# First version of the gated cross-attention plus grouped-expert FFN kernel: two phases, hand-queued engines, rotating PSUM banks and split-precision matmuls

A Trainium2 kernel in raw Bass, reviewed for correctness before it was run.

## The reference

~~~python
import numpy as np
import jax
import jax.numpy as jnp
def _softmax(x, axis=-1):
    return jax.nn.softmax(x, axis=axis)
def _gelu(x):
    return jax.nn.gelu(x, approximate=True)
def _silu(x):
    return jax.nn.silu(x)
def _sigmoid(x):
    return jax.nn.sigmoid(x)
def _layernorm(x, axis=-1, eps=1e-05):
    m = jnp.mean(x, axis=axis, keepdims=True)
    v = jnp.var(x, axis=axis, keepdims=True)
    return (x - m) / jnp.sqrt(v + eps)
def _scatter_add(tgt, idx, src, axis=0):
    return tgt.at[idx].add(src)
def _segment_sum(src, seg, n):
    return jax.ops.segment_sum(src, seg, n)
kernel_name = 'mk_flamingo_gated_d1_seqx_r4_d8d570'
def setup_inputs(seed: int=0):
    np.random.seed(seed)
    _w = jnp.asarray
    def _rec_inputs():
        import jax
        import jax.numpy as jnp
        _rk = jax.random.key(seed)
        x = 7.22e-05 + 1 * jax.random.normal(jax.random.fold_in(_rk, 1), (32, 256, 256), jnp.float32)
        _lenS = 256 - jax.random.randint(jax.random.fold_in(_rk, 7), (32,), 0, max(1, 256 // 4) + 1, jnp.int32)
        _lenS2 = 77 - jax.random.randint(jax.random.fold_in(_rk, 8), (32,), 0, max(1, 77 // 4) + 1, jnp.int32)
        _ctx_1024P = jax.random.normal(jax.random.fold_in(_rk, 11), (32, 16, 256), jnp.float32)
        _ctx_1024c = jax.random.dirichlet(jax.random.fold_in(_rk, 511), 0.3 * jnp.ones((16,), jnp.float32), (32, 77))
        _ctx_1024t = jnp.einsum('bsk,bkd->bsd', _ctx_1024c, _ctx_1024P)
        _ctx_1024t = _ctx_1024t * jax.lax.rsqrt(jnp.mean(jnp.square(_ctx_1024t)) + 1e-12) * 0.953939
        ctx_1024 = 4.13588e-05 + 0.999923 * (_ctx_1024t + 0.3 * jax.random.normal(jax.random.fold_in(_rk, 611), (32, 77, 256), jnp.float32))
        _validS = jnp.arange(256)[None, :] < _lenS[:, None]
        _validS2 = jnp.arange(77)[None, :] < _lenS2[:, None]
        _causal = jnp.tril(jnp.ones((256, 256), dtype=bool))
        mask_BxS2_if0 = jnp.where(jnp.ones((32, 77), dtype=bool), 0, 1).astype(jnp.int32)
        _g = jax.random.normal(jax.random.fold_in(_rk, 9001), (2, 1), jnp.float32)
        _g = jnp.sign(_g) * jnp.maximum(jnp.abs(_g), 1.0) + (_g == 0) * 1.0
        g_xattn = _g[0]
        g_ffn = _g[1]
        return (x, ctx_1024, mask_BxS2_if0, g_xattn, g_ffn)
    x, ctx_1024, mask_BxS2_if0, g_xattn, g_ffn = _rec_inputs()
    def _L0_xattn_setup():
        import jax, jax.numpy as jnp
        import numpy as np
        HEAD_NUM = 16
        NEG_INF = float('-inf')
        key = jax.random.key(seed)
        ks = jax.random.split(key, 4)
        B, S, D = (4, 512, 256)
        q = jax.random.normal(ks[0], (B, S, D), dtype=jnp.float32)
        k = jax.random.normal(ks[1], (B, S, D), dtype=jnp.float32)
        v = jax.random.normal(ks[2], (B, S, D), dtype=jnp.float32)
        W = jax.random.normal(ks[3], (D, D), dtype=jnp.float32) / np.sqrt(D)
        b = jnp.zeros((D,), dtype=jnp.float32)
        mask = jnp.zeros((B, S), dtype=jnp.int32)
        return {'q': q, 'k': k, 'v': v, 'W': W, 'b': b, 'mask': mask}
    _L0_xattn_all = _L0_xattn_setup()
    _L0_xattn_in = {k: v for k, v in _L0_xattn_all.items() if k in ('W', 'b')}
    del _L0_xattn_all
    def _L0_ffn_setup():
        import jax, jax.numpy as jnp
        import numpy as np
        MODEL_DIM = 256
        HIDDEN = 512
        NUM_GROUPS = 2
        EXPERTS_PER_GP = 4
        NUM_EXPERTS = NUM_GROUPS * EXPERTS_PER_GP
        TOP_K = 2
        B, T = (2, 512)
        def _swiglu(x):
            a, b = jnp.split(x, 2, axis=-1)
            return jax.nn.silu(a) * b
        key = jax.random.key(seed)
        ks = jax.random.split(key, 7)
        s = 0.02
        return {'x': jax.random.normal(ks[0], (B, T, MODEL_DIM), jnp.float32), 'w_in': jax.random.normal(ks[1], (HIDDEN * 2, MODEL_DIM), jnp.float32) * s, 'w_out': jax.random.normal(ks[2], (MODEL_DIM, HIDDEN), jnp.float32) * s, 'w1': jax.random.normal(ks[3], (HIDDEN * 2, MODEL_DIM), jnp.float32) * s, 'w2': jax.random.normal(ks[4], (NUM_EXPERTS, MODEL_DIM, HIDDEN), jnp.float32) * s, 'wg': jax.random.normal(ks[5], (NUM_GROUPS, MODEL_DIM), jnp.float32) * s, 'we': jax.random.normal(ks[6], (NUM_EXPERTS, MODEL_DIM), jnp.float32) * s, 'gb': jnp.zeros((NUM_GROUPS,), jnp.float32), 'eb': jnp.zeros((NUM_EXPERTS,), jnp.float32)}
    _L0_ffn_all = _L0_ffn_setup()
    _L0_ffn_in = {k: v for k, v in _L0_ffn_all.items() if k in ('w_in', 'w_out', 'w1', 'w2', 'wg', 'we', 'gb', 'eb')}
    del _L0_ffn_all
    return {'x': x, 'ctx_1024': ctx_1024, 'mask_BxS2_if0': mask_BxS2_if0, 'g_xattn': g_xattn, 'g_ffn': g_ffn, 'L0_xattn_W': _L0_xattn_in['W'], 'L0_xattn_b': _L0_xattn_in['b'], 'L0_ffn_w_in': _L0_ffn_in['w_in'], 'L0_ffn_w_out': _L0_ffn_in['w_out'], 'L0_ffn_w1': _L0_ffn_in['w1'], 'L0_ffn_w2': _L0_ffn_in['w2'], 'L0_ffn_wg': _L0_ffn_in['wg'], 'L0_ffn_we': _L0_ffn_in['we'], 'L0_ffn_gb': _L0_ffn_in['gb'], 'L0_ffn_eb': _L0_ffn_in['eb']}
def reference(x, ctx_1024, mask_BxS2_if0, g_xattn, g_ffn, L0_xattn_W, L0_xattn_b, L0_ffn_w_in, L0_ffn_w_out, L0_ffn_w1, L0_ffn_w2, L0_ffn_wg, L0_ffn_we, L0_ffn_gb, L0_ffn_eb):
    import jax
    import jax.numpy as jnp
    def _L0_xattn_ref(q, k, v, W, b, mask):
        import jax, jax.numpy as jnp
        import numpy as np
        HEAD_NUM = 16
        NEG_INF = float('-inf')
        B, Sq, D = q.shape
        Sk = k.shape[1]
        H = HEAD_NUM
        dh = D // H
        qh = q.reshape(B, Sq, H, dh).transpose(0, 2, 1, 3)
        kh = k.reshape(B, Sk, H, dh).transpose(0, 2, 1, 3)
        vh = v.reshape(B, Sk, H, dh).transpose(0, 2, 1, 3)
        scores = jnp.einsum('bhqd,bhkd->bhqk', qh, kh) / jnp.sqrt(jnp.asarray(dh, q.dtype))
        pad = mask[:, None, None, :]
        causal = jnp.triu(jnp.ones((Sq, Sk), dtype=jnp.int32), k=1)[None, None]
        merged = jnp.where(causal == 1, causal, pad)
        scores = jnp.where(merged == 1, NEG_INF, scores)
        attn = jax.nn.softmax(scores, axis=-1)
        out = jnp.einsum('bhqk,bhkd->bhqd', attn, vh)
        out = out.transpose(0, 2, 1, 3).reshape(B, Sq, D)
        return out @ W.T + b
    def _L0_ffn_ref(x, w_in, w_out, w1, w2, wg, we, gb, eb):
        import jax, jax.numpy as jnp
        import numpy as np
        MODEL_DIM = 256
        HIDDEN = 512
        NUM_GROUPS = 2
        EXPERTS_PER_GP = 4
        NUM_EXPERTS = NUM_GROUPS * EXPERTS_PER_GP
        TOP_K = 2
        B, T = (2, 512)
        def _swiglu(x):
            a, b = jnp.split(x, 2, axis=-1)
            return jax.nn.silu(a) * b
        Bs, Ts, C = x.shape
        S = Bs * Ts
        flat = x.reshape(S, C)
        shared = _swiglu(flat @ w_in.T) @ w_out.T
        g_probs = jax.nn.softmax(flat @ wg.T + gb, axis=-1)
        g_idx = jnp.argmax(g_probs, axis=-1)
        e_logits = flat @ we.T + eb
        egid = jnp.arange(NUM_EXPERTS) // EXPERTS_PER_GP
        masked = jnp.where(g_idx[:, None] == egid[None, :], e_logits, -jnp.inf)
        e_probs = jax.nn.softmax(masked, axis=-1)
        g_prob = jnp.take_along_axis(g_probs, g_idx[:, None], axis=1)
        p_expert = e_probs * g_prob
        topv, topi = jax.lax.top_k(p_expert, TOP_K)
        w_se = jnp.zeros((S, NUM_EXPERTS), x.dtype).at[jnp.arange(S)[:, None], topi].add(topv)
        h = _swiglu(flat @ w1.T)
        routed = jnp.zeros_like(shared)
        for e in range(NUM_EXPERTS):
            routed = routed + h * w_se[:, e:e + 1] @ w2[e].T
        return (shared + routed).reshape(Bs, Ts, C)
    x = x + jnp.tanh(g_xattn[0]) * _L0_xattn_ref(_layernorm(x, axis=-1), ctx_1024, ctx_1024, L0_xattn_W, L0_xattn_b, mask_BxS2_if0)
    x = x + jnp.tanh(g_ffn[0]) * _L0_ffn_ref(_layernorm(x, axis=-1), L0_ffn_w_in, L0_ffn_w_out, L0_ffn_w1, L0_ffn_w2, L0_ffn_wg, L0_ffn_we, L0_ffn_gb, L0_ffn_eb)
    return x
_drawn_inputs = setup_inputs
def setup_inputs(seed=0):
    import zlib
    import numpy as np
    out = dict(_drawn_inputs(seed))
    spreads = {'L0_xattn_b': (0.0, 0.1), 'L0_ffn_gb': (0.0, 0.8), 'L0_ffn_eb': (0.0, 0.8)}
    factors = {'L0_ffn_w_in': 8.634,
     'L0_ffn_w1': 8.0,
     'L0_ffn_w2': 8.0,
     'L0_ffn_wg': 8.0,
     'L0_ffn_we': 8.0,
     'L0_ffn_w_out': 3.115}
    for name, (base, spread) in spreads.items():
        noise = np.random.default_rng([zlib.crc32(name.encode()), seed]).standard_normal(out[name].shape)
        drawn = base * np.exp(spread * noise) if base else spread * noise
        out[name] = jnp.asarray(drawn.astype(out[name].dtype))
    for name, factor in factors.items():
        out[name] = (out[name] * factor).astype(out[name].dtype)
    return out
~~~

## The kernel

A first version; none has passed the check yet.

The kernel computes the whole block on one core with explicit semaphores. Python code records closures per engine in `Queues` and emits them into a `Block` at the end. Phase 1 interleaves attention for batches 2c and 2c+1 with the shared FFN and router logits of the previous chunk, keeping `PA` and `PF` banks apart. Phase 2 computes the top-2 expert weights on the vector engine and adds the routed experts. Matmul operands are split into float32r high and low parts so that three products give nearly fp32 accuracy.

~~~python
from contextlib import ExitStack
import concourse.bass as bass
from concourse import mybir
F = mybir.dt.float32
R = mybir.dt.float32r
BF = mybir.dt.bfloat16
I32 = mybir.dt.int32
ALU = mybir.AluOpType
ACT = mybir.ActivationFunctionType
AX = mybir.AxisListType.X
P = 128
NB, S, D, K = 32, 256, 256, 77
H, DH = 16, 16
G = 2
KR = 100
HID = 512
NE = 8
EPS = 1e-5
NEG = -1e30
NEGP = -3e38
class Queues:
    def __init__(self, sems):
        self.sems = sems
        self.count = {}
        self.lists = {e: [] for e in ("pe", "act", "dve", "pool", "sp")}
    def op(self, eng, fn, *waits, mark=True):
        ev = None
        if mark:
            self.count[eng] = self.count.get(eng, 0) + 1
            ev = (eng, self.count[eng])
        self.lists[eng].append((waits, fn, eng if mark else None, 1))
        return ev
    def dma(self, eng, sem, fn, *waits):
        self.count[sem] = self.count.get(sem, 0) + 16
        self.lists[eng].append((waits, fn, sem, 16))
        return (sem, self.count[sem])
    def emit(self, eng, e):
        seen = {}
        for waits, fn, sem, inc in self.lists[eng]:
            for w in waits:
                if w is None:
                    continue
                name, value = w
                if seen.get(name, 0) < value:
                    e.wait_ge(self.sems[name], value)
                    seen[name] = value
            ins = fn(e)
            if sem is not None:
                ins.then_inc(self.sems[sem], inc)
        for name, value in self.count.items():
            if eng == "sp" and seen.get(name, 0) < value:
                e.wait_ge(self.sems[name], value)
class Banks:
    def __init__(self, tensors):
        self.t = tensors
        self.free = [[] for _ in tensors]
        self.n = 0
    def take(self):
        i = self.n % len(self.t)
        self.n += 1
        waits = self.free[i]
        self.free[i] = []
        return self.t[i], i, waits
    def release(self, i, *evs):
        self.free[i] = list(evs)
def build(nc, A, out):
    ctx = ExitStack()
    with ctx:
        names = ["pe", "act", "dve", "pool", "w0", "w1", "w2", "w3", "cst", "gl", "wst", "mk0", "mk1", "kf0", "kf1", "vf0", "vf1",
                 "kd0", "kd1", "x0", "x1", "x2", "xs0", "xs1", "mt0", "mt1", "yn0", "yn1", "yr0", "yr1",
                 "ly0", "ly1", "o0", "o1", "wa", "wb"]
        sems = {n: ctx.enter_context(nc.semaphore("s_" + n)) for n in names}
        q = Queues(sems)
        y = nc.dram_tensor("y_dram", (NB * S, 2 * D), F, kind="Internal").ap()
        banks = [ctx.enter_context(nc.psum_tensor(f"bank{i}", [P, 512], F)) for i in range(8)]
        PA = Banks(banks[0:4])
        PF = Banks(banks[4:8])
        def sbs(c):
            def sb(name, shape, dt=F):
                return c.enter_context(nc.sbuf_tensor(name, shape, dt))
            return sb
        sb = sbs(ctx)
        ident = sb("ident", [P, P])
        LG = sb("LG", [P, 64, 10])
        gx = sb("gx", [P, 2])
        tg = sb("tg", [P, 3])
        ones8 = sb("ones8", [P, 2])
        ph1 = ExitStack()
        sb = sbs(ph1)
        identb = sb("identb", [P, P], BF)
        caus = sb("caus", [P, K])
        mhalf = sb("mhalf", [P, 2])
        mkT = sb("mkT", [K, NB], I32)
        pbias = sb("pbias", [K, NB])
        brow = sb("brow", [P, D])
        lbias = sb("lbias", [10, 1])
        winh = sb("winh", [P, 2, 1024], R)
        winl = sb("winl", [P, 2, 1024], R)
        woh = sb("woh", [P, 4, D], R)
        wol = sb("wol", [P, 4, D], R)
        wth = sb("wth", [P, 2, D], R)
        wtl = sb("wtl", [P, 2, D], R)
        wgf = sb("wgf", [P, 2, 10])
        wgh = sb("wgh", [P, 2, P], R)
        wgl = sb("wgl", [P, 2, P], R)
        mk = sb("mk", [P, 2, G, K], I32)
        rmf = sb("rmf", [P, K])
        rmb = sb("rmb", [P, 2, 2, K], BF)
        kf = sb("kf", [P, 2 * G, K])
        khi = sb("khi", [P, 2 * G, K], R)
        klo = sb("klo", [P, 2 * G, K], R)
        vf = sb("vf", [K, G, D])
        Vau = sb("Vau", [K, 2, G, H, 32])
        Kst = sb("Kst", [KR, 2, G, H, K], R)
        Kbd = sb("Kbd", [P, 2, G, H, K], R)
        xt = sb("xt", [P, 2, 2, D])
        xb = sb("xb", [P, 2, 2, D])
        st = sb("st", [P, 2, 2, 6])
        mv = sb("mv", [P, 2, 2, 2])
        ve = sb("ve", [P, 2, 2])
        rs = sb("rs", [P, 2, 2])
        xn = sb("xn", [P, 2, D])
        xTh = sb("xTh", [P, 2, 2, S], R)
        xTl = sb("xTl", [P, 2, 2, S], R)
        Xs = sb("Xs", [KR, 2, 8, S], R)
        mx = sb("mx", [P, 2, 2, H])
        mneg = sb("mneg", [P, 2, 2, H])
        mcat = sb("mcat", [P, 2, 2, 4, 8], R)
        mT = sb("mT", [32, 2, S], R)
        Pt = sb("Pt", [P, H, S])
        OT = sb("OT", [P, 4, S])
        rden = sb("rden", [P, 2, H])
        att = sb("att", [P, 2, H, DH])
        aTh = sb("aTh", [P, 2, S], R)
        aTl = sb("aTl", [P, 2, S], R)
        x1 = sb("x1", [P, 4, 2, D])
        xn2 = sb("xn2", [P, 2, D])
        x2h = sb("x2h", [P, 2, 2, 512], R)
        x2l = sb("x2l", [P, 2, 2, 512], R)
        tt = sb("tt", [P, 512])
        gf = sb("gf", [P, 2, 512])
        gh = sb("gh", [P, 4, 512], R)
        gl = sb("gl", [P, 4, 512], R)
        res = sb("res", [P, 2, 2, D])
        lgT = sb("lgT", [10, 512])
        c_id0 = q.op("pool", lambda e: e.memset(ident[:, :], 0.0))
        c_cz = q.op("pool", lambda e: e.memset(caus[:, :], 0.0))
        c_id = q.op("pool", lambda e: e.affine_select(out=ident[:, :], in_=ident[:, :], compare_op=ALU.not_equal,
                    fill=1.0, base=0, pattern=[[-1, P]], channel_multiplier=1), c_id0)
        c_ca = q.op("pool", lambda e: e.affine_select(out=caus[:, :], in_=caus[:, :], compare_op=ALU.is_ge,
                    fill=NEG, base=0, pattern=[[-1, K]], channel_multiplier=1), c_cz)
        c_idb = q.op("dve", lambda e: e.tensor_copy(identb[:, :], ident[:, :]), c_id)
        c_mh = q.op("pool", lambda e: e.memset(mhalf[:, :], -0.5))
        c_kb0 = q.op("dve", lambda e: e.memset(Kbd[:, :, :, :, :].bitcast(F), 0.0))
        c_ks0 = q.op("dve", lambda e: e.memset(Kst[0:96, :, :, :, :].bitcast(F), 0.0))
        c_ks1 = q.op("pool", lambda e: e.memset(Kst[96:KR, :, :, :, :].bitcast(F), 1.0))
        kp = Kst[96:KR, :, :, :, :].rearrange("r s g (p j) k -> r (s g p) j k", j=2)
        for j, rows in ((0, (1, 3)), (1, (0, 2))):
            for r in rows:
                c_ks1 = q.op("pool", lambda e, j=j, r=r: e.affine_select(
                    out=kp[:, :, j, :], in_=kp[:, :, j, :].bitcast(F), compare_op=ALU.not_equal, fill=0.0,
                    base=-r, pattern=[[0, 2 * G * 8], [0, K]], channel_multiplier=1), c_ks1)
        c_va = q.op("dve", lambda e: e.memset(Vau[:, :, :, :, :], 0.0))
        c_va1 = q.op("dve", lambda e: e.memset(Vau[:, :, :, :, 16:17], 1.0), c_va)
        c_wg0 = q.op("dve", lambda e: e.memset(wgh[:, :, :].bitcast(F), 0.0))
        c_wg1 = q.op("dve", lambda e: e.memset(wgl[:, :, :].bitcast(F), 0.0))
        d_c = q.dma("sp", "cst", lambda e: e.dma_start(mkT[:, :], A["maskT"]))
        d_c = q.dma("sp", "cst", lambda e: e.dma_start(brow[:, :], A["L0_xattn_b"].partition_broadcast(P)))
        d_c = q.dma("sp", "cst", lambda e: e.dma_start(gx[:, 0:1], A["g_xattn"].partition_broadcast(P)))
        d_c = q.dma("sp", "cst", lambda e: e.dma_start(gx[:, 1:2], A["g_ffn"].partition_broadcast(P)))
        d_c = q.dma("sp", "cst", lambda e: e.dma_start(lbias[0:2, :], A["L0_ffn_gb"].rearrange("(n a) -> n a", a=1)))
        d_c = q.dma("sp", "cst", lambda e: e.dma_start(lbias[2:10, :], A["L0_ffn_eb"].rearrange("(n a) -> n a", a=1)))
        d_c = q.dma("sp", "cst", lambda e: e.dma_start(wgf[:, :, 0:2], A["wgT"].rearrange("(c p) n -> p c n", p=P)))
        d_c = q.dma("sp", "cst", lambda e: e.dma_start(wgf[:, :, 2:10], A["weT"].rearrange("(c p) n -> p c n", p=P)))
        stage = Pt[:, :, :].rearrange("p h s -> p (h s)")
        d_w0 = q.dma("sp", "w0", lambda e: e.dma_start(
            stage[:, 0:2048].rearrange("p (c n) -> p c n", c=2), A["winT"].rearrange("(c p) n -> p c n", p=P)))
        d_w1 = q.dma("sp", "w1", lambda e: e.dma_start(
            stage[:, 2048:3072].rearrange("p (c n) -> p c n", c=4), A["woutT"].rearrange("(c p) n -> p c n", p=P)))
        d_w2 = q.dma("sp", "w2", lambda e: e.dma_start(
            stage[:, 3072:3584].rearrange("p (c n) -> p c n", c=2), A["WT"].rearrange("(c p) n -> p c n", p=P)))
        def split(src, hi, lo, *w):
            a = q.op("act", lambda e: e.activation(hi, src, ACT.Copy), *w)
            return q.op("dve", lambda e: e.tensor_tensor(lo, src, hi.bitcast(F), ALU.subtract), a, *w), a
        c_tg = q.op("act", lambda e: e.activation(tg[:, 0:2], gx[:, :], ACT.Tanh), d_c)
        c_tgh = q.op("dve", lambda e: e.tensor_scalar(tg[:, 2:3], tg[:, 1:2], 0.5, None, ALU.mult), c_tg)
        c_b = q.op("dve", lambda e: e.tensor_scalar(brow[:, :], brow[:, :], tg[:, 0:1], None, ALU.mult), c_tg, d_c)
        c_pb = q.op("dve", lambda e: e.tensor_scalar(pbias[:, :], mkT[:, :], 1.0, NEGP, ALU.is_equal, ALU.mult), d_c)
        w_g, _ = split(wgf[:, :, :], wgh[:, :, 0:10], wgl[:, :, 0:10], d_c, c_wg0, c_wg1)
        w_t, _ = split(stage[:, 3072:3584].rearrange("p (c n) -> p c n", c=2), wth[:, :, :], wtl[:, :, :], d_w2)
        w_in, _ = split(stage[:, 0:2048].rearrange("p (c n) -> p c n", c=2), winh[:, :, :], winl[:, :, :], d_w0)
        w_out, _ = split(stage[:, 2048:3072].rearrange("p (c n) -> p c n", c=4), woh[:, :, :], wol[:, :, :], d_w1)
        Pt_free = [w_out]
        E = {}
        def kv(gi):
            s = gi % 2
            b0 = gi * G
            old = [E.get(("pv", b0 - 2 * G + i)) for i in range(G)] + [E.get(("mm", b0 - 2 * G + i)) for i in range(G)]
            olds = [E.get(("sT", b0 - 2 * G + i)) for i in range(G)]
            d = q.dma("sp", f"mk{s}", lambda e: e.dma_start(
                mk[:, s, :, :], A["mask_BxS2_if0"][b0:b0 + G, :].partition_broadcast(P)),
                *[E.get(("rm", b0 - 2 * G + i)) for i in range(G)])
            E["mk", gi] = d
            dk = q.dma("sp", f"kf{s}", lambda e: e.dma_start(
                kf[:, :, :], A["ctxT"][b0:b0 + G].rearrange("b (c p) k -> p (b c) k", p=P)), E.get(("ks", gi - 1)))
            dv = q.dma("sp", f"vf{s}", lambda e: e.dma_start(
                vf[:, :, :], A["ctx_1024"][b0:b0 + G].rearrange("b k d -> k b d")), E.get(("vau", gi - 1)))
            E["vau", gi] = q.op("pool", lambda e: e.tensor_copy(
                Vau[:, s, :, :, 0:16], vf[:, :, :].rearrange("k g (h d) -> k g h d", h=H)), dv, c_va1, *old)
            prev = E.get(("kd", gi - 1))
            a = q.op("act", lambda e: e.activation(khi[:, :, :], kf[:, :, :], ACT.Copy), dk, prev)
            l = q.op("dve", lambda e: e.tensor_tensor(klo[:, :, :], kf[:, :, :], khi[:, :, :].bitcast(F),
                                                      ALU.subtract), a, dk, prev)
            E["ks", gi] = l
            for hh in range(8):
                src = slice(16 * hh, 16 * hh + 16)
                for r, t in enumerate((khi, klo, khi)):
                    o = 32 * r + 16 * (hh % 2)
                    dst = Kst[o:o + 16, s, :, :, :].rearrange("p g (c m) k -> p (g c) m k", m=8)[:, :, hh, :]
                    dd = q.dma("sp", f"kd{s}", lambda e, dst=dst, t=t, src=src: e.dma_start(dst.bitcast(F), t[src, :, :].bitcast(F)),
                               l, a, c_ks0, *old, *olds)
                dst = Kbd[src, s, :, :, :].rearrange("p g (c m) k -> p (g c) m k", m=8)[:, :, hh, :]
                dd = q.dma("sp", f"kd{s}", lambda e, dst=dst, src=src: e.dma_start(dst.bitcast(F), khi[src, :, :].bitcast(F)),
                           a, c_kb0, *old)
            E["kd", gi] = dd
        def load_x(b):
            E["x", b] = q.dma("sp", f"x{b % 2}", lambda e: e.dma_start(
                xt[:, b % 2, :, :], A["x"][b].rearrange("(t p) d -> p t d", p=P)), E.get(("xb", b - 2)), E.get(("xn", b - 2)))
        def norm(src, dst, k, w, wdst):
            for t in range(2):
                a = q.op("dve", lambda e, t=t: e.bn_stats(st[:, k, t, :], src[:, t, :]), *w)
            for t in range(2):
                a = q.op("dve", lambda e, t=t: e.bn_aggr(mv[:, k, t, :], st[:, k, t, :]), a)
            a = q.op("dve", lambda e: e.tensor_scalar(ve[:, k, :], mv[:, k, :, 1], EPS, None, ALU.add), a)
            r = q.op("pool", lambda e: e.tensor_tensor(rs[:, k, :], ve[:, k, :], mhalf[:, :], ALU.pow), a, c_mh)
            for t in range(2):
                a = q.op("dve", lambda e, t=t: e.tensor_scalar(
                    dst[:, t, :], src[:, t, :], mv[:, k, t, 0:1], rs[:, k, t:t + 1], ALU.subtract, ALU.mult),
                    r, *wdst)
            return a
        def transposed(src, dh, dl, w, wdst):
            bk, i, free = PA.take()
            v = bk[:, :].rearrange("p (c t) -> p c t", c=2)
            for t in range(2):
                for c in range(2):
                    last = t == 1 and c == 1
                    m = q.op("pe", lambda e, t=t, c=c: e.transpose(
                        v[:, c, t * P:(t + 1) * P], src[:, t, c * P:(c + 1) * P], ident[:, :]),
                        c_id, *w, *free, mark=last)
            h = q.op("act", lambda e: e.activation(dh, v, ACT.Copy), m, *wdst)
            l = q.op("dve", lambda e: e.tensor_tensor(dl, v, dh.bitcast(F), ALU.subtract), h, m, *wdst)
            PA.release(i, l, h)
            return h, l, m
        def s1(b):
            s = b % 2
            src = xt[:, b % 2, :, :]
            n = norm(src, xn[:, :, :], 0, [E["x", b]], [E.get(("xnT", b - 1))])
            E["xn", b] = n
            E["xb", b] = q.op("pool", lambda e: e.tensor_tensor(
                xb[:, s, :, :], src, brow[:, :].unsqueeze(1).broadcast_to([P, 2, D]), ALU.add),
                E["x", b], c_b, E.get(("x1", b - 2)))
            yield
            h, l, m = transposed(xn[:, :, :], xTh[:, s, :, :], xTl[:, s, :, :], [n],
                                 [E.get(("xs", b - 2)), E.get(("mm", b - 2))])
            E["xnT", b] = m
            E["xTh", b] = h
            for pp in range(4):
                src_ = slice(32 * pp, 32 * pp + 32)
                for r, t in enumerate((xTh, xTh, xTl)):
                    dst = Xs[32 * r:32 * r + 32, s, :, :].rearrange("p (c m) t -> p c m t", m=4)[:, :, pp, :]
                    d = q.dma("sp", f"xs{s}", lambda e, dst=dst, t=t, src_=src_: e.dma_start(dst.bitcast(F), t[src_, s, :, :].bitcast(F)),
                              h, l, E.get(("sT", b - 2)))
            E["xs", b] = d
            yield
        def s2(b):
            s, gi, g = b % 2, b // G, b % G
            ks = gi % 2
            pm = q.op("dve", lambda e: e.tensor_scalar(rmf[:, :], mk[:, ks, g, :], 1.0, NEG, ALU.is_equal, ALU.mult),
                      E["mk", gi], E.get(("rm", b - 1)))
            a = q.op("dve", lambda e: e.tensor_copy(rmb[:, s, 1, :], rmf[:, :]), pm, E.get(("mm", b - 2)))
            a = q.op("dve", lambda e: e.tensor_tensor(rmb[:, s, 0, :], rmf[:, :], caus[:, :], ALU.add), pm, c_ca,
                     E.get(("mm", b - 2)))
            E["rm", b] = a
            for t in range(2):
                for f in range(4):
                    bk, i, free = PA.take()
                    o = bk[:, 0:4 * K].rearrange("p (h k) -> p h k", h=4)
                    q.op("pe", lambda e, o=o, t=t, f=f: e.matmul(
                        o, xTh[:, s, f // 2, t * P:(t + 1) * P],
                        Kbd[:, ks, g, 4 * f:4 * f + 4, :], start=True, stop=False),
                        E["xTh", b], E["kd", gi], *free, mark=False)
                    m = q.op("pe", lambda e, o=o, t=t: e.matmul(
                        o, identb[:, :], rmb[:, s, t, :].unsqueeze(1).broadcast_to([P, 4, K]),
                        start=False, stop=True), c_idb, a)
                    r = q.op("dve", lambda e, o=o, t=t, f=f: e.reduce_max(
                        mx[:, s, t, 4 * f:4 * f + 4], o, AX), m)
                    PA.release(i, r)
                yield
            E["mm", b] = m
            n = q.op("dve", lambda e: e.tensor_scalar(mneg[:, s, :, :], mx[:, s, :, :], -1.0, None, ALU.mult), r)
            v = mneg[:, s, :, :].rearrange("p t (m j) -> p t j m", j=2)
            hi = q.op("dve", lambda e: e.tensor_copy(mcat[:, s, :, 0:2, :], v), n, E.get(("mT", b - 2)))
            lo = q.op("dve", lambda e: e.tensor_tensor(mcat[:, s, :, 2:4, :], v, mcat[:, s, :, 0:2, :].bitcast(F),
                                                       ALU.subtract), hi)
            bk, i, free = PA.take()
            for t in range(2):
                m = q.op("pe", lambda e, t=t: e.transpose(
                    bk[0:32, t * P:(t + 1) * P],
                    mcat[:, s, t, :, :].rearrange("p a m -> p (a m)").bitcast(F), ident[:, :]), lo, *free, mark=t == 1)
            E["mT", b] = m
            c = q.op("act", lambda e: e.activation(mT[:, s, :], bk[0:32, 0:S], ACT.Copy), m, E.get(("md", b - 2)))
            PA.release(i, c)
            for k in range(4):
                d = q.dma("sp", f"mt{s}", lambda e, k=k: e.dma_start(
                    Xs[96 + k:97 + k, s, :, :].bitcast(F), mT[8 * k:8 * k + 8, s, :].bitcast(F)), c, E.get(("sT", b - 2)))
            E["md", b] = d
            yield
        def s3(b):
            s, gi, g = b % 2, b // G, b % G
            ks = gi % 2
            for p in range(8):
                bk, i, free = PA.take()
                for j in range(2):
                    m = q.op("pe", lambda e, p=p, j=j, bk=bk: e.matmul(
                        bk[0:K, j * S:(j + 1) * S], Kst[:, ks, g, 2 * p + j, :], Xs[:, s, p, :],
                        start=True, stop=True), E["xs", b], E["md", b], E["kd", gi], c_ks1, *free, mark=j == 1)
                x = q.op("act", lambda e, p=p, bk=bk: e.activation(
                    Pt[0:K, 2 * p:2 * p + 2, :], bk[0:K, :].rearrange("k (j t) -> k j t", j=2), ACT.Exp,
                    bias=pbias[:, b:b + 1], scale=0.25), m, c_pb, E.get(("pv", b - 1)), *Pt_free)
                PA.release(i, x)
                if p % 2 == 1:
                    v = Pt[0:K, 2 * p - 2:2 * p + 2, 0:K]
                    E["P", b, p // 2] = q.op("pool", lambda e, v=v: e.affine_select(
                        out=v, in_=v, compare_op=ALU.is_ge, fill=0.0, base=0,
                        pattern=[[0, 4], [1, K]], channel_multiplier=-1), x)
                    yield
            E["sT", b] = m
            for f in range(2):
                bk, i, free = PA.take()
                for gg in range(2):
                    for j in range(4):
                        h = 8 * f + 4 * gg + j
                        m = q.op("pe", lambda e, h=h, j=j, gg=gg, bk=bk: e.matmul(
                            bk[32 * j:32 * j + 32, gg * S:(gg + 1) * S], Vau[:, ks, g, h, :], Pt[0:K, h, :],
                            start=True, stop=True), E["P", b, h // 4], E["vau", gi], *free, mark=gg == 1 and j == 3)
                c = q.op("act", lambda e, f=f, bk=bk: e.activation(
                    OT[:, 2 * f:2 * f + 2, :], bk[:, :].rearrange("p (a t) -> p a t", a=2), ACT.Copy),
                    m, E.get(("oT", b - 1)))
                PA.release(i, c)
                yield
            E["pv", b] = m
            for t in range(2):
                bk, i, free = PA.take()
                for gq in range(4):
                    m = q.op("pe", lambda e, gq=gq, t=t, bk=bk: e.transpose(
                        bk[:, gq * P:(gq + 1) * P], OT[:, gq, t * P:(t + 1) * P], ident[:, :]),
                        c, *free, mark=gq == 3)
                v = bk[:, :].rearrange("p (h d) -> p h d", h=H)
                r = q.op("dve", lambda e, t=t, v=v: e.reciprocal(rden[:, t, :], v[:, :, 16]), m,
                         E.get(("att", b - 1)))
                a = q.op("dve", lambda e, t=t, v=v: e.tensor_tensor(
                    att[:, t, :, :], v[:, :, 0:16], rden[:, t, :].unsqueeze(2).broadcast_to([P, H, DH]), ALU.mult),
                    r, E.get(("attT", b - 1)))
                PA.release(i, a)
            E["att", b] = a
            E["oT", b] = m
            yield
        def s4(b):
            s = b % 2
            h, l, m = transposed(att[:, :, :, :].rearrange("p t h d -> p t (h d)"), aTh[:, :, :], aTl[:, :, :],
                                 [E["att", b]], [E.get(("pj", b - 1))])
            E["attT", b] = m
            yield
            bk, i, free = PA.take()
            v = bk[:, :].rearrange("p (t n) -> p t n", t=2)
            for t in range(2):
                n = 0
                for c in range(2):
                    for x, w in ((aTh, wth), (aTh, wtl), (aTl, wth)):
                        m = q.op("pe", lambda e, t=t, c=c, x=x, w=w, n=n: e.matmul(
                            v[:, t, :], x[:, c, t * P:(t + 1) * P], w[:, c, :], start=n == 0, stop=n == 5),
                            h, l, w_t, *free, mark=t == 1 and n == 5)
                        n += 1
            E["pj", b] = m
            a = q.op("dve", lambda e: e.scalar_tensor_tensor(
                x1[:, b % 4, :, :], v, tg[:, 0:1], xb[:, s, :, :], ALU.mult, ALU.add), m, E["xb", b],
                E.get(("res", b - 4)), E.get(("n2", b - 4)))
            E["x1", b] = a
            PA.release(i, a)
            yield
            n = norm(x1[:, b % 4, :, :], xn2[:, :, :], 1, [a], [E.get(("yn", b - 1)), E.get(("x2T", b - 1))])
            E["n2", b] = n
            E["yn", b] = q.dma("sp", f"yn{s}", lambda e: e.dma_start(
                y[b * S:(b + 1) * S, 0:D].rearrange("(t p) d -> p t d", p=P), xn2[:, :, :]), n)
            c = b // 2
            o = (b % 2) * S
            h, l, m = transposed(xn2[:, :, :], x2h[:, c % 2, :, o:o + S], x2l[:, c % 2, :, o:o + S], [n],
                                 [E.get(("hid", c - 2)), E.get(("lgm", c - 2))])
            E["x2T", b] = m
            E["x2h", b], E["x2l", b] = h, l
            yield
        def ffn1(c):
            s = c % 2
            ready = [E[k, b] for k in ("x2h", "x2l") for b in (2 * c, 2 * c + 1)]
            bk, i, free = PF.take()
            n = 0
            for cc in range(2):
                for w, x in ((wgh, x2h), (wgh, x2l), (wgl, x2h)):
                    m = q.op("pe", lambda e, cc=cc, w=w, x=x, n=n: e.matmul(
                        bk[:, :], w[:, cc, :], x[:, s, cc, :], start=n == 0, stop=n == 5),
                        w_g, *ready, *free, mark=n == 5)
                    n += 1
            E["lgm", c] = m
            a = q.op("act", lambda e: e.activation(lgT[:, :], bk[0:10, :], ACT.Identity, bias=lbias[:, 0:1]), m, d_c,
                     E.get(("lgt", c - 1)))
            PF.release(i, a)
            yield
            for fc in range(4):
                (ba, ia, fa), (bb, ib, fb) = PF.take(), PF.take()
                for bk, free, off in ((ba, fa, fc * P), (bb, fb, 512 + fc * P)):
                    n = 0
                    for cc in range(2):
                        for w, x in ((winh, x2h), (winh, x2l), (winl, x2h)):
                            m = q.op("pe", lambda e, cc=cc, w=w, x=x, n=n, off=off, bk=bk: e.matmul(
                                bk[:, :], w[:, cc, off:off + P], x[:, s, cc, :], start=n == 0, stop=n == 5),
                                w_in, *free, mark=n == 5)
                            n += 1
                    if bk is ba:
                        ma = m
                g2 = fc % 2
                t_ = q.op("act", lambda e, ba=ba: e.activation(tt[:, :], ba[:, :], ACT.Tanh, scale=0.5), ma,
                          E.get("gf"))
                u_ = q.op("dve", lambda e, ba=ba: e.scalar_tensor_tensor(
                    tt[:, :], tt[:, :], 1.0, ba[:, :], ALU.add, ALU.mult), t_)
                f_ = q.op("dve", lambda e, bb=bb, g2=g2: e.tensor_tensor(gf[:, g2, :], tt[:, :], bb[:, :], ALU.mult),
                          u_, m, E.get(("glo", g2)))
                E["gf"] = f_
                PF.release(ia, u_, t_)
                PF.release(ib, f_)
                h_ = q.op("act", lambda e, fc=fc, g2=g2: e.activation(gh[:, fc, :], gf[:, g2, :], ACT.Copy), f_,
                          E.get(("so", c - 1)))
                l_ = q.op("pool", lambda e, fc=fc, g2=g2: e.tensor_tensor(
                    gl[:, fc, :], gf[:, g2, :], gh[:, fc, :].bitcast(F), ALU.subtract), h_, E.get(("so", c - 1)))
                E["glo", g2] = l_
                yield
            E["hid", c] = m
            bk, i, free = PF.take()
            for t in range(4):
                m = q.op("pe", lambda e, t=t, bk=bk: e.transpose(
                    bk[:, 16 * t:16 * t + 10], lgT[:, t * P:(t + 1) * P], ident[0:10, 0:10]), a, *free, mark=t == 3)
            E["lgt", c] = m
            cp = q.op("dve", lambda e, bk=bk: e.tensor_copy(
                LG[:, 4 * c:4 * c + 4, :], bk[:, 0:64].rearrange("p (t n) -> p t n", t=4)[:, :, 0:10]), m)
            E["LG", c] = cp
            PF.release(i, cp)
            yield
            for hb in range(2):
                b = 2 * c + hb
                bk, i, free = PF.take()
                v = bk[:, :].rearrange("p (t n) -> p t n", t=2)
                for t in range(2):
                    o = hb * S + t * P
                    n = 0
                    for fc in range(4):
                        for x, w in ((gh, woh), (gh, wol), (gl, woh)):
                            m = q.op("pe", lambda e, t=t, fc=fc, x=x, w=w, n=n, o=o, v=v: e.matmul(
                                v[:, t, :], x[:, fc, o:o + P], w[:, fc, :], start=n == 0, stop=n == 11),
                                w_out, l_, *free, mark=t == 1 and n == 11)
                            n += 1
                r = q.op("dve", lambda e, hb=hb, b=b, v=v: e.scalar_tensor_tensor(
                    res[:, hb, :, :], v, tg[:, 2:3], x1[:, b % 4, :, :], ALU.mult, ALU.add), m, E["x1", b],
                    E.get(("yr", b - 2)))
                E["res", b] = r
                PF.release(i, r)
                E["yr", b] = q.dma("sp", f"yr{hb}", lambda e, hb=hb, b=b: e.dma_start(
                    y[b * S:(b + 1) * S, D:2 * D].rearrange("(t p) d -> p t d", p=P), res[:, hb, :, :]), r)
                yield
            E["so", c] = m
        def front(b):
            for g_ in (s1(b), s2(b), s3(b), s4(b)):
                yield from g_
        def mix(gens):
            gens = list(gens)
            while gens:
                for g_ in list(gens):
                    if next(g_, "end") == "end":
                        gens.remove(g_)
        kv(0)
        load_x(0)
        load_x(1)
        chunks = NB // 2
        for c in range(chunks + 1):
            gens = []
            if c < chunks:
                if c + 1 < chunks:
                    kv(c + 1)
                def two(c=c):
                    for b in (2 * c, 2 * c + 1):
                        yield from front(b)
                        if b + 2 < NB:
                            load_x(b + 2)
                gens.append(two())
            if c > 0:
                gens.append(ffn1(c - 1))
            mix(gens)
        end1 = [(n, v) for n, v in q.count.items()]
        ph1.close()
        ph2 = ExitStack()
        sb = sbs(ph2)
        w1h = sb("w1h", [P, 2, 1024], R)
        w1l = sb("w1l", [P, 2, 1024], R)
        w2h = sb("w2h", [P, 4, NE, D], R)
        w2l = sb("w2l", [P, 4, NE, D], R)
        wst = sb("wst", [P, 2, 2048])
        yt = sb("yt", [P, 2, 4, 512])
        z2h = sb("z2h", [P, 2, 512], R)
        z2l = sb("z2l", [P, 2, 512], R)
        tt2 = sb("tt2", [P, 512])
        uu2 = sb("uu2", [P, 512])
        gf2 = sb("gf2", [P, 2, 512])
        gh2 = sb("gh2", [P, 4, 512], R)
        gl2 = sb("gl2", [P, 4, 512], R)
        ot = sb("ot", [P, 2, 4, D])
        W8 = sb("W8", [P, 64, NE])
        T1 = sb("T1", [P, 24, 64])
        T8 = sb("T8", [P, 3, 64, NE])
        PB = Banks(banks)
        parts = [("w1", 0)] + [("w2", f) for f in range(4)]
        for n, (kind, f) in enumerate(parts):
            s = n % 2
            if kind == "w1":
                src = A["w1T"].rearrange("(c p) n -> p c n", p=P)
                dst = wst[:, s, :].rearrange("p (c n) -> p c n", c=2)
                hi, lo = w1h[:, :, :], w1l[:, :, :]
            else:
                src = A["w2T"][:, f * P:(f + 1) * P, :].rearrange("e p n -> p e n")
                dst = wst[:, s, :].rearrange("p (c n) -> p c n", c=NE)
                hi, lo = w2h[:, f, :, :], w2l[:, f, :, :]
            d = q.dma("sp", "wa" if s == 0 else "wb", lambda e, src=src, dst=dst: e.dma_start(dst, src),
                      *(end1 if n < 2 else [E["wsp", n - 2]]))
            l, a = split(dst, hi, lo, d, *end1)
            E["wsp", n] = l
        w_all = l
        nt = 64
        l2 = LG[:, :, 0:2]
        l8 = LG[:, :, 2:10].rearrange("p t (g k) -> p t g k", g=2)
        chain = [None]
        def v(fn, *w):
            chain[0] = q.op("dve", fn, chain[0], *w)
            return chain[0]
        def T(i):
            return T1[:, 2 * i:2 * i + 2, :].rearrange("p g t -> p t g")
        ge = T8[:, 0, :, :].rearrange("p t (g k) -> p t g k", g=2)
        wn = T8[:, 1, :, :].rearrange("p t (g k) -> p t g k", g=2)
        w8 = W8[:, :, :].rearrange("p t (g k) -> p t g k", g=2)
        v(lambda e: e.tensor_tensor(T1[:, 22, :], l2[:, :, 1], l2[:, :, 0], ALU.is_gt), *end1)
        v(lambda e: e.tensor_tensor(T1[:, 23, :], l2[:, :, 1], l2[:, :, 0], ALU.subtract))
        v(lambda e: e.scalar_tensor_tensor(T1[:, 21, :], T1[:, 23, :], -1.0, T1[:, 23, :], ALU.mult, ALU.min))
        a = q.op("act", lambda e: e.activation(T1[:, 20, :], T1[:, 21, :], ACT.Exp), chain[0])
        v(lambda e: e.tensor_scalar(T1[:, 20, :], T1[:, 20, :], 1.0, None, ALU.add), a)
        v(lambda e: e.tensor_copy(T(9)[:, :, 1], T1[:, 22, :]))
        v(lambda e: e.tensor_scalar(T(9)[:, :, 0], T1[:, 22, :], -1.0, 1.0, ALU.mult, ALU.add))
        v(lambda e: e.tensor_reduce(T(0), l8, AX, ALU.max))
        v(lambda e: e.tensor_tensor(ge, l8, T(0).unsqueeze(3).broadcast_to([P, nt, 2, 4]), ALU.subtract))
        a = q.op("act", lambda e: e.activation(ge, ge, ACT.Exp), chain[0])
        v(lambda e: e.tensor_reduce(T(1), ge, AX, ALU.add), a)
        v(lambda e: e.tensor_tensor(T(1), T(1), T1[:, 20, :].unsqueeze(2).broadcast_to([P, nt, 2]), ALU.mult))
        v(lambda e: e.reciprocal(T(1), T(1)))
        v(lambda e: e.tensor_tensor(T(1), T(1), T(9), ALU.mult))
        v(lambda e: e.tensor_scalar(T(1), T(1), tg[:, 2:3], None, ALU.mult))
        pair = {}
        for n, (i, j) in enumerate([(0, 1), (0, 2), (0, 3), (1, 2), (1, 3), (2, 3)]):
            pair[i, j] = T(2 + n)
            v(lambda e, i=i, j=j: e.tensor_tensor(pair[i, j], l8[:, :, :, i], l8[:, :, :, j], ALU.is_ge))
        for k in range(4):
            first = True
            for (i, j), c_ in pair.items():
                if k not in (i, j):
                    continue
                if first:
                    if i == k:
                        v(lambda e, k=k, c_=c_: e.tensor_copy(wn[:, :, :, k], c_))
                    else:
                        v(lambda e, k=k, c_=c_: e.tensor_scalar(wn[:, :, :, k], c_, -1.0, 1.0, ALU.mult, ALU.add))
                    first = False
                elif i == k:
                    v(lambda e, k=k, c_=c_: e.tensor_tensor(wn[:, :, :, k], wn[:, :, :, k], c_, ALU.add))
                else:
                    v(lambda e, k=k, c_=c_: e.scalar_tensor_tensor(wn[:, :, :, k], wn[:, :, :, k], 1.0, c_, ALU.add,
                                                                   ALU.subtract))
        v(lambda e: e.tensor_scalar(wn, wn, 2.0, None, ALU.is_ge))
        v(lambda e: e.tensor_tensor(wn, wn, ge, ALU.mult))
        routed = v(lambda e: e.tensor_tensor(w8, wn, T(1).unsqueeze(3).broadcast_to([P, nt, 2, 4]), ALU.mult))
        def load_y(c):
            E["y", c] = q.dma("sp", f"ly{c % 2}", lambda e: e.dma_start(
                yt[:, c % 2, :, :], y[c * 512:(c + 1) * 512, :].rearrange("(t p) d -> p t d", p=P)),
                *end1, E.get(("acc", c - 2)), E.get(("z", c - 2)))
        def ffn2(c):
            s = c % 2
            for t2 in range(2):
                bk, i, free = PB.take()
                vv = bk[:, :].rearrange("p (c t) -> p c t", c=2)
                for t in range(2):
                    for cc in range(2):
                        m = q.op("pe", lambda e, t=t, cc=cc, vv=vv, t2=t2: e.transpose(
                            vv[:, cc, t * P:(t + 1) * P], yt[:, s, 2 * t2 + t, cc * P:(cc + 1) * P], ident[:, :]),
                            E["y", c], *free, mark=t == 1 and cc == 1)
                dh, dl = z2h[:, :, t2 * S:(t2 + 1) * S], z2l[:, :, t2 * S:(t2 + 1) * S]
                h = q.op("act", lambda e, dh=dh, vv=vv: e.activation(dh, vv, ACT.Copy), m, E.get(("hid2", c - 1)), *end1)
                l = q.op("dve", lambda e, dh=dh, dl=dl, vv=vv: e.tensor_tensor(dl, vv, dh.bitcast(F), ALU.subtract), h)
                PB.release(i, l, h)
            E["z", c] = m
            for fc in range(4):
                (ba, ia, fa), (bb, ib, fb) = PB.take(), PB.take()
                for bk, free, off in ((ba, fa, fc * P), (bb, fb, 512 + fc * P)):
                    n = 0
                    for cc in range(2):
                        for w, x in ((w1h, z2h), (w1h, z2l), (w1l, z2h)):
                            m = q.op("pe", lambda e, cc=cc, w=w, x=x, n=n, off=off, bk=bk: e.matmul(
                                bk[:, :], w[:, cc, off:off + P], x[:, cc, :], start=n == 0, stop=n == 5),
                                w_all, h, l, *free, mark=n == 5)
                            n += 1
                    if bk is ba:
                        ma = m
                g2 = fc % 2
                t_ = q.op("act", lambda e, ba=ba: e.activation(tt2[:, :], ba[:, :], ACT.Tanh, scale=0.5), ma,
                          E.get("u2"))
                u_ = q.op("dve", lambda e, ba=ba: e.scalar_tensor_tensor(
                    uu2[:, :], tt2[:, :], 1.0, ba[:, :], ALU.add, ALU.mult), t_, E.get("gf2"))
                E["u2"] = u_
                f_ = q.op("dve", lambda e, bb=bb, g2=g2: e.tensor_tensor(gf2[:, g2, :], uu2[:, :], bb[:, :], ALU.mult),
                          u_, m, E.get(("glo2", g2)))
                E["gf2"] = f_
                PB.release(ia, u_, t_)
                PB.release(ib, f_)
                h_ = q.op("act", lambda e, fc=fc, g2=g2: e.activation(gh2[:, fc, :], gf2[:, g2, :], ACT.Copy), f_,
                          E.get(("so2", c - 1)))
                l_ = q.op("pool", lambda e, fc=fc, g2=g2: e.tensor_tensor(
                    gl2[:, fc, :], gf2[:, g2, :], gh2[:, fc, :].bitcast(F), ALU.subtract), h_, E.get(("so2", c - 1)))
                E["glo2", g2] = l_
            E["hid2", c] = m
            for t in range(4):
                acc = None
                for ep in range(4):
                    bk, i, free = PB.take()
                    vv = bk[:, :].rearrange("p (e n) -> p e n", e=2)
                    n = 0
                    for fc in range(4):
                        for x, w in ((gh2, w2h), (gh2, w2l), (gl2, w2h)):
                            m = q.op("pe", lambda e, t=t, fc=fc, x=x, w=w, n=n, vv=vv, ep=ep: e.matmul(
                                vv, x[:, fc, t * P:(t + 1) * P], w[:, fc, 2 * ep:2 * ep + 2, :],
                                start=n == 0, stop=n == 11), l_, *free, mark=n == 11)
                            n += 1
                    for k in range(2):
                        e_ = 2 * ep + k
                        src = yt[:, s, t, D:2 * D] if e_ == 0 else ot[:, s, t, :]
                        acc = q.op("dve", lambda e, vv=vv, k=k, e_=e_, t=t, src=src: e.scalar_tensor_tensor(
                            ot[:, s, t, :], vv[:, k, :], W8[:, 4 * c + t, e_:e_ + 1], src, ALU.mult, ALU.add),
                            m, acc, routed, E["y", c], E.get(("st", c - 2)))
                    PB.release(i, acc)
            E["so2", c] = m
            E["acc", c] = acc
            E["st", c] = q.dma("sp", f"o{s}", lambda e: e.dma_start(
                out.rearrange("b s d -> (b s) d")[c * 512:(c + 1) * 512, :].rearrange("(t p) d -> p t d", p=P),
                ot[:, s, :, :]), acc)
        load_y(0)
        load_y(1)
        for bi in range(8):
            PB.release(bi, *end1)
        for c in range(16):
            ffn2(c)
            if c + 2 < 16:
                load_y(c + 2)
        ph2.close()
        block = ctx.enter_context(nc.Block())
        @block.sync
        def _(e):
            q.emit("sp", e)
        @block.scalar
        def _(e):
            q.emit("act", e)
        @block.vector
        def _(e):
            q.emit("dve", e)
        @block.gpsimd
        def _(e):
            q.emit("pool", e)
        @block.tensor
        def _(e):
            q.emit("pe", e)
def kernel(**inputs):
    import numpy as _np
    import concourse.bacc as _bacc
    from concourse import mybir as _mybir
    from concourse.bass_utils import run_bass_kernel_spmd as _run
    a = {k: _np.asarray(v) for k, v in inputs.items()}
    arrays = {k: a[k] for k in ("x", "ctx_1024", "mask_BxS2_if0", "g_xattn", "g_ffn", "L0_xattn_b", "L0_ffn_gb",
                                "L0_ffn_eb")}
    arrays["maskT"] = a["mask_BxS2_if0"].T
    arrays["ctxT"] = a["ctx_1024"].transpose(0, 2, 1)
    arrays["WT"] = a["L0_xattn_W"].T
    arrays["winT"] = a["L0_ffn_w_in"].T
    arrays["woutT"] = a["L0_ffn_w_out"].T
    arrays["w1T"] = a["L0_ffn_w1"].T
    arrays["w2T"] = a["L0_ffn_w2"].transpose(0, 2, 1)
    arrays["wgT"] = a["L0_ffn_wg"].T
    arrays["weT"] = a["L0_ffn_we"].T
    nc = _bacc.Bacc("TRN2", target_bir_lowering=False, num_devices=1)
    ins, aps = {}, {}
    for n, v in arrays.items():
        v = _np.ascontiguousarray(v)
        ins[f"in_{n}"] = v
        aps[n] = nc.dram_tensor(f"in_{n}", v.shape, _mybir.dt.from_np(v.dtype), kind="ExternalInput").ap()
    o = nc.dram_tensor("out_0", (NB, S, D), _mybir.dt.float32, kind="ExternalOutput").ap()
    build(nc, aps, o)
    r = _run(nc, [ins], core_ids=[0])
    return r.results[0]["out_0"]
~~~

## The check

The check is the build for the chip, then a run in the instruction-level simulator with its race detector on. The run must end, and the outputs must be finite and agree with the reference within bounds. The ways it can end:

A. it passes
B. a data race: two accesses to the same memory (SBUF, PSUM or DRAM) that nothing orders, a PSUM bank conflict among them
C. a semaphore race: a wait that different increments can meet, or an increment or clear that is not ordered with a wait and can change what the wait sees
D. deadlock or hang: instructions wait on each other for ever, whether the build finds the cycle, the simulator stops, or the run times out
E. NaN or inf turns up in an output or on the way
F. wrong values: finite, but they differ from the reference by more than the check allows
G. a read of memory that was never written or still holds another tile's data, or an access out of bounds
H. the build refuses the kernel: no space, an operand or instruction that the hardware rules do not allow, or a check of the builder such as low-precision accumulation
I. the chip stops the program with an error

## The review, before the run

**Deadlock.** Every wait names an event recorded earlier, and each engine runs in recording order, so no cycle can form. The last SP waits cover every count.

**DMA semaphores.** `cst`, `kd`, `xs` and `mt` are shared by many transfers, but only the final total is awaited. Each refill waits for consumers of the previous round (`old`, `olds`, `sT`, `ks`, `vau`). Safe.

**SBUF reuse.** These reuses were traced and are closed by a wait:
- `Pt` as weight stage is closed by `Pt_free = [w_out]`.
- `x1[b % 4]` is closed by `res(b-4)` and `n2(b-4)`.
- `x2h`/`x2l` are closed by `hid(c-2)` and `lgm(c-2)`.
- `gf`, `gh`, `tt`, `xn2`, `res` and `lgT` also wait for their readers.
- Phase 2 overlays phase 1 only behind `end1`.

**Space.** Phase 1 needs about 211,370 bytes per partition of roughly 212,990. That is tight but fits with modest padding. Phase 2 needs about 173,000.

**Layout and numerics.**
- `Kst` rows 0–95 pair with `Xs` as hi·hi, lo·hi and hi·lo. Rows 96–99 carry the negated row maximum, a shift that cancels in softmax.
- The causal select, the denominator in column 16 and the pairwise top-2 with lower-index ties match the reference.
- The factor 0.5 in `tg[:, 2:3]` cancels the doubled SiLU.
- No uninitialised read was found.

**Build doubts.** The `mt` DMA pairs `[1, 8, 256]` with `[8, 256]`. Float32r operands are filled through `bitcast(F)` by DMA and memset. Pool uses `ALU.pow`. None of these is shown to be illegal.

**Closures and banks: the least trusted place.** The lambdas run in `emit`, long after recording. Most bind `bk=bk`. The logits block of `ffn1` does not: `lambda e, cc=cc, w=w, x=x, n=n: e.matmul(bk[:, :], ...)`, and likewise `e.activation(lgT[:, :], bk[0:10, :], ...)`. `bk` is reassigned later in the same generator, so both see its last value.

Each chunk takes 12 `PF` banks, and 12 mod 4 is 0, so the order repeats:
- logits: 0
- fc0: 1, 2
- fc1: 3, 0
- fc2: 1, 2
- fc3: 3, 0
- logit transpose: 1
- outputs: 2, 3

The logits are therefore written to and read from `PF` bank 3, while `take`/`release` guard bank 0. Writer and reader agree, so the values can still be right. The ordering must be checked by hand.

- *Against the previous chunk's output in bank 3.* The logits wait for `x2l(2c+1)` on DVE, recorded well after the previous `res`. This is ordered by accident.
- *Against fc1, which writes `ba` = bank 3.* Its `free` list holds only the previous chunk's `res`. The ACT read `a` was released to bank 0, so only fc1's second group, `bb`, waits for it, after `ba` has been written.
- *Chunks 0–14.* A front runs beside `ffn1`. In round 3 its score matmuls wait for `xTh`, an ACT event recorded after `a`, before fc1 reaches PE. This is ordered, again by accident.
- *Chunk 15.* In the last trip `gens` holds only `ffn1(15)`. From the logits through fc0 to fc1 `ba`, PE waits only on old events, and on none of ACT from `a` on. ACT's read of bank 3, partitions 0–9, and PE's write of the same bank are unordered.

Twelve fc0 matmuls probably keep them apart in time, which would leave the data right, but nothing enforces it. The Trainium skill's page "PSUM — Partial Sum Buffer" says the hardware does not arbitrate such overlap and asks for a semaphore guard per bank and quadrant. A happens-before detector should report it.

The other late-bound `bk`, in the `mcat` transpose of `s2` and in the `mT` activation after it, is the last assignment in its generator and is correct.

Chances: A 0.13, B 0.62, C 0.02, D 0.02, E 0.01, F 0.05, G 0.02, H 0.12, I 0.01.

Forecast: B

## The result

The version failed with a data race.

~~~text
RaceCondition: Serialization hazard (Pool instruction with Q7 core 6 writing SBUF partitions 96-111 then Pool instruction with Q7 core 0 writing SBUF partitions 96-111): the earlier instruction is Pool instruction #10 and engine Pool is only synchronized with Pool instructions through #6 when the current instruction issues; two Q7 cores both reading, or both writing, the same 16 SBUF partitions at the same time can corrupt data and hang the Pool engine (seen on trn2 hardware). Make the Pool engine wait for the earlier instruction's completion before it issues the current one.
Earlier instruction:
I-7952 :  PL Memset out=[dt.float32@mhalf_set:[[2, 128], [1, 2]]] mode=Const constant=3204448256  update:S[s_pool]++1
Current instruction:
I-7953 :  PL Memset out=[dt.float32@Kst_set+473088:[[4928, 4], [1, 4928]]] mode=Const constant=1065353216  update:S[s_pool]++1
~~~

## The repair

A later version passed the same check. Against the failing version:

~~~diff
--- before.py
+++ after.py
@@ -143,21 +143,25 @@
         gl = sb("gl", [P, 4, 512], R)
         res = sb("res", [P, 2, 2, D])
         lgT = sb("lgT", [10, 512])
-        c_id0 = q.op("pool", lambda e: e.memset(ident[:, :], 0.0))
-        c_cz = q.op("pool", lambda e: e.memset(caus[:, :], 0.0))
-        c_id = q.op("pool", lambda e: e.affine_select(out=ident[:, :], in_=ident[:, :], compare_op=ALU.not_equal,
+        pooled = [None]
+        def pool(fn, *waits):
+            pooled[0] = q.op("pool", fn, pooled[0], *waits)
+            return pooled[0]
+        c_id0 = pool(lambda e: e.memset(ident[:, :], 0.0))
+        c_cz = pool(lambda e: e.memset(caus[:, :], 0.0))
+        c_id = pool(lambda e: e.affine_select(out=ident[:, :], in_=ident[:, :], compare_op=ALU.not_equal,
                     fill=1.0, base=0, pattern=[[-1, P]], channel_multiplier=1), c_id0)
-        c_ca = q.op("pool", lambda e: e.affine_select(out=caus[:, :], in_=caus[:, :], compare_op=ALU.is_ge,
+        c_ca = pool(lambda e: e.affine_select(out=caus[:, :], in_=caus[:, :], compare_op=ALU.is_ge,
                     fill=NEG, base=0, pattern=[[-1, K]], channel_multiplier=1), c_cz)
         c_idb = q.op("dve", lambda e: e.tensor_copy(identb[:, :], ident[:, :]), c_id)
-        c_mh = q.op("pool", lambda e: e.memset(mhalf[:, :], -0.5))
+        c_mh = pool(lambda e: e.memset(mhalf[:, :], -0.5))
         c_kb0 = q.op("dve", lambda e: e.memset(Kbd[:, :, :, :, :].bitcast(F), 0.0))
         c_ks0 = q.op("dve", lambda e: e.memset(Kst[0:96, :, :, :, :].bitcast(F), 0.0))
-        c_ks1 = q.op("pool", lambda e: e.memset(Kst[96:KR, :, :, :, :].bitcast(F), 1.0))
+        c_ks1 = pool(lambda e: e.memset(Kst[96:KR, :, :, :, :].bitcast(F), 1.0))
         kp = Kst[96:KR, :, :, :, :].rearrange("r s g (p j) k -> r (s g p) j k", j=2)
         for j, rows in ((0, (1, 3)), (1, (0, 2))):
             for r in rows:
-                c_ks1 = q.op("pool", lambda e, j=j, r=r: e.affine_select(
+                c_ks1 = pool(lambda e, j=j, r=r: e.affine_select(
                     out=kp[:, :, j, :], in_=kp[:, :, j, :].bitcast(F), compare_op=ALU.not_equal, fill=0.0,
                     base=-r, pattern=[[0, 2 * G * 8], [0, K]], channel_multiplier=1), c_ks1)
         c_va = q.op("dve", lambda e: e.memset(Vau[:, :, :, :, :], 0.0))
@@ -205,7 +209,7 @@
                 kf[:, :, :], A["ctxT"][b0:b0 + G].rearrange("b (c p) k -> p (b c) k", p=P)), E.get(("ks", gi - 1)))
             dv = q.dma("sp", f"vf{s}", lambda e: e.dma_start(
                 vf[:, :, :], A["ctx_1024"][b0:b0 + G].rearrange("b k d -> k b d")), E.get(("vau", gi - 1)))
-            E["vau", gi] = q.op("pool", lambda e: e.tensor_copy(
+            E["vau", gi] = pool(lambda e: e.tensor_copy(
                 Vau[:, s, :, :, 0:16], vf[:, :, :].rearrange("k g (h d) -> k g h d", h=H)), dv, c_va1, *old)
             prev = E.get(("kd", gi - 1))
             a = q.op("act", lambda e: e.activation(khi[:, :, :], kf[:, :, :], ACT.Copy), dk, prev)
@@ -232,7 +236,7 @@
             for t in range(2):
                 a = q.op("dve", lambda e, t=t: e.bn_aggr(mv[:, k, t, :], st[:, k, t, :]), a)
             a = q.op("dve", lambda e: e.tensor_scalar(ve[:, k, :], mv[:, k, :, 1], EPS, None, ALU.add), a)
-            r = q.op("pool", lambda e: e.tensor_tensor(rs[:, k, :], ve[:, k, :], mhalf[:, :], ALU.pow), a, c_mh)
+            r = pool(lambda e: e.tensor_tensor(rs[:, k, :], ve[:, k, :], mhalf[:, :], ALU.pow), a, c_mh)
             for t in range(2):
                 a = q.op("dve", lambda e, t=t: e.tensor_scalar(
                     dst[:, t, :], src[:, t, :], mv[:, k, t, 0:1], rs[:, k, t:t + 1], ALU.subtract, ALU.mult),
@@ -256,7 +260,7 @@
             src = xt[:, b % 2, :, :]
             n = norm(src, xn[:, :, :], 0, [E["x", b]], [E.get(("xnT", b - 1))])
             E["xn", b] = n
-            E["xb", b] = q.op("pool", lambda e: e.tensor_tensor(
+            E["xb", b] = pool(lambda e: e.tensor_tensor(
                 xb[:, s, :, :], src, brow[:, :].unsqueeze(1).broadcast_to([P, 2, D]), ALU.add),
                 E["x", b], c_b, E.get(("x1", b - 2)))
             yield
@@ -330,7 +334,7 @@
                 PA.release(i, x)
                 if p % 2 == 1:
                     v = Pt[0:K, 2 * p - 2:2 * p + 2, 0:K]
-                    E["P", b, p // 2] = q.op("pool", lambda e, v=v: e.affine_select(
+                    E["P", b, p // 2] = pool(lambda e, v=v: e.affine_select(
                         out=v, in_=v, compare_op=ALU.is_ge, fill=0.0, base=0,
                         pattern=[[0, 4], [1, K]], channel_multiplier=-1), x)
                     yield
@@ -406,12 +410,12 @@
             n = 0
             for cc in range(2):
                 for w, x in ((wgh, x2h), (wgh, x2l), (wgl, x2h)):
-                    m = q.op("pe", lambda e, cc=cc, w=w, x=x, n=n: e.matmul(
+                    m = q.op("pe", lambda e, cc=cc, w=w, x=x, n=n, bk=bk: e.matmul(
                         bk[:, :], w[:, cc, :], x[:, s, cc, :], start=n == 0, stop=n == 5),
                         w_g, *ready, *free, mark=n == 5)
                     n += 1
             E["lgm", c] = m
-            a = q.op("act", lambda e: e.activation(lgT[:, :], bk[0:10, :], ACT.Identity, bias=lbias[:, 0:1]), m, d_c,
+            a = q.op("act", lambda e, bk=bk: e.activation(lgT[:, :], bk[0:10, :], ACT.Identity, bias=lbias[:, 0:1]), m, d_c,
                      E.get(("lgt", c - 1)))
             PF.release(i, a)
             yield
@@ -439,7 +443,7 @@
                 PF.release(ib, f_)
                 h_ = q.op("act", lambda e, fc=fc, g2=g2: e.activation(gh[:, fc, :], gf[:, g2, :], ACT.Copy), f_,
                           E.get(("so", c - 1)))
-                l_ = q.op("pool", lambda e, fc=fc, g2=g2: e.tensor_tensor(
+                l_ = pool(lambda e, fc=fc, g2=g2: e.tensor_tensor(
                     gl[:, fc, :], gf[:, g2, :], gh[:, fc, :].bitcast(F), ALU.subtract), h_, E.get(("so", c - 1)))
                 E["glo", g2] = l_
                 yield
@@ -635,7 +639,7 @@
                 PB.release(ib, f_)
                 h_ = q.op("act", lambda e, fc=fc, g2=g2: e.activation(gh2[:, fc, :], gf2[:, g2, :], ACT.Copy), f_,
                           E.get(("so2", c - 1)))
-                l_ = q.op("pool", lambda e, fc=fc, g2=g2: e.tensor_tensor(
+                l_ = pool(lambda e, fc=fc, g2=g2: e.tensor_tensor(
                     gl2[:, fc, :], gf2[:, g2, :], gh2[:, fc, :].bitcast(F), ALU.subtract), h_, E.get(("so2", c - 1)))
                 E["glo2", g2] = l_
             E["hid2", c] = m
~~~

## Which parts matter

Each of these was run through the same check:

- the repair without its part at lines 160 to 208 (from `c_ks1 = q.op("pool", lambda e, j=j, r=r: e.affine_select(`) of the failing version: passed the check
- the repair without its part at lines 235 to 259 (from `r = q.op("pool", lambda e: e.tensor_tensor(rs[:, k, :], ve[:, k, :], m`) of the failing version: passed the check
- the repair without its part at lines 333 to 333 (from `E["P", b, p // 2] = q.op("pool", lambda e, v=v: e.affine_select(`) of the failing version: passed the check
- the repair without its part at lines 442 to 638 (from `l_ = q.op("pool", lambda e, fc=fc, g2=g2: e.tensor_tensor(`) of the failing version: passed the check
- only the part of the repair at lines 146 to 156 (from `c_id0 = q.op("pool", lambda e: e.memset(ident[:, :], 0.0))`) of the failing version: failed with a data race ("PsumBankConflict: PSUM bank conflict (core 0): Activation READ(bank7) and the earlier PE WRITE(bank7) both use PSUM bank 7, partitions 0-31, and nothing orders them: the earlier instruction is PE instruction #4238 and engine Activation is only synchronized with PE instructions through #4220. Two engines may not access one 2048-byte PSUM bank within the same 32-partition quadrant at the same time, reads included and whether or not their bytes overlap (here partitions 0-127 on PE and 0-9 on Activation): the bank is one single-ported RAM per partition and t")
- the repair without its part at lines 409 to 414 (from `m = q.op("pe", lambda e, cc=cc, w=w, x=x, n=n: e.matmul(`) of the failing version: failed with a data race ("PsumBankConflict: PSUM bank conflict (core 0): Activation READ(bank7) and the earlier PE WRITE(bank7) both use PSUM bank 7, partitions 0-31, and nothing orders them: the earlier instruction is PE instruction #4238 and engine Activation is only synchronized with PE instructions through #4220. Two engines may not access one 2048-byte PSUM bank within the same 32-partition quadrant at the same time, reads included and whether or not their bytes overlap (here partitions 0-127 on PE and 0-9 on Activation): the bank is one single-ported RAM per partition and t")

## Why

The queue gives Pool two neighbouring set-up instructions with nothing between them. `c_mh = q.op("pool", lambda e: e.memset(mhalf[:, :], -0.5))` covers all 128 partitions. `c_ks1 = q.op("pool", lambda e: e.memset(Kst[96:KR, :, :, :, :].bitcast(F), 1.0))` covers partitions 96 to 99. Neither call names an event, so `emit` writes no `wait_ge` before either.

The two tensors share no bytes. The checker objects to the pair of Q7 cores. By its message, core 6 writes partitions 96–111 for the `mhalf` memset, and core 0 writes the same block for the `Kst` memset. A plausible reading is that cores are counted from an instruction's first partition, here 96; only the message supports that. Program order does not hold core 0 back until core 6 has finished.

The last Pool wait written before this pair is the one for `c_cz`, in front of the `caus` select. That agrees with Pool being "only synchronized" through an instruction earlier than the `mhalf` memset. How the tool arrives at #6 and #10 is not shown.

The repair adds a helper, `pooled[0] = q.op("pool", fn, pooled[0], *waits)`, so each Pool instruction waits for the one before it. For the reported pair, the `Kst` memset now waits on `c_mh`. That is a real ordering and so a cure. With only lines 146 to 156 repaired, the Pool message is gone and the check stops at a PSUM conflict instead.

The second fault is separate. In `ffn1` the logits matmuls and the `lgT` activation use `bk` without binding it. The lambdas run in `emit`, after the last `take` has rebound `bk`. `PF` serves 12 takes a chunk (1 + 8 + 1 + 2), so the last is `PF` bank 3, which is `banks[7]`. The logits go there while `take` and `release` guard `PF` bank 0.

The PE numbers place the conflict. One batch records 4 + 18 + 40 + 20 = 82 PE instructions, and one `ffn1` records 6 + 48 + 4 + 48 = 106. Before `ffn1(15)` there are 32·82 + 15·106 = 4214. Its six logits matmuls end at #4220, the twelve of fc0 at #4232, and the six of fc1's `ba` group at #4238. Those are the two numbers in the message. Activation waited for the logits and reads bank 7. PE writes fc1 into the same bank without waiting for that read.

Binding `bk=bk` in both lambdas puts the logits into the bank whose list receives `a`. This too is a cure. Without lines 409 to 414 the check fails with this same conflict, so that part is needed.

The four other parts of the chain (lines 160 to 208, 235 to 259, 333 and 442 to 638) were each left out alone, and the check still passed. None of them is individually required. Leaving out all four together was run only with the `bk` part left out too, and that run stopped at the PSUM conflict. A smaller repair might be `c_mh` as a wait on the `Kst` memset plus the two `bk=bk` bindings (not run).

Two things stay open. One is whether Pool hazards beyond the reported pair would appear if the other four parts were dropped together and the `bk` bindings kept. The other is whether PE overwrote the logits in time, or the tool only found the two accesses unordered. The message calls the PE write the earlier one, and no run compared the logits.

## On a chip

The Pool fault can do harm: the tool message says such overlap can corrupt data and hang the Pool engine, seen on trn2 hardware, and the Trainium skill's page "GPSIMD Engine Reference" states that consecutive Pool instructions are no barrier between Q7 cores. The bank conflict would raise an error and may give wrong data if the two accesses met in time, as the Trainium skill's page "PSUM — Partial Sum Buffer" says. No chip run is shown for either.

## The review in hindsight

The letter was right, but the race that came first is not the one the review named.

It traced the second race correctly. It found the late-bound `bk`, the slip from `PF` bank 0 to bank 3, partitions 0–9, chunk 15, and fc1's `ba` group. The PE numbers #4220 and #4238 fit that place exactly. Its judgement that chunks 0–14 are ordered by accident also fits, since the tool reports chunk 15.

It missed the Pool pair. Its section on reuse goes by buffer, and "each engine runs in recording order, so no cycle can form" treats an engine's order only as protection from deadlock. Pool against Pool was never listed. Reading the five `q.op("pool", ...)` calls before the `Kst` memset would have shown that `c_mh` and that memset carry no wait and both touch partitions 96–99. The bytes are disjoint, so a trace by buffer could not find it. That core 0 serves a write starting at partition 96 appears only in the message.

One remark remains unproved: "Twelve fc0 matmuls probably keep them apart in time". The message lists the PE write as the earlier access.

## What to carry to other kernels

On Pool, list the instructions that no completion wait separates by 16-partition block and Q7 core, not only by buffer. Two writes, even to disjoint tensors, need a wait between them when different cores serve the same 16 partitions, as the message reports here for starts 0 and 96; by the same message this holds for two reads as well. In kernels that record lambdas and run them later, check that every name reassigned later in the same function, after the lambda is recorded, is bound as a default argument. The waits that a rotating pool hands out are meant for the bank that was taken, so check that the instruction really uses that bank.
